# MoE-style last layer: token rows carry their own index, unselected rows are normalised early, and finished rows are scattered straight to the output

A Trainium2 kernel in Tile, reviewed for correctness before it was run.

## The reference

~~~python
import numpy as np
import jax
import jax.numpy as jnp
def _softmax(x, axis=-1):
    return jax.nn.softmax(x, axis=axis)
def _gelu(x):
    return jax.nn.gelu(x, approximate=True)
def _silu(x):
    return jax.nn.silu(x)
def _sigmoid(x):
    return jax.nn.sigmoid(x)
def _layernorm(x, axis=-1, eps=1e-05):
    m = jnp.mean(x, axis=axis, keepdims=True)
    v = jnp.var(x, axis=axis, keepdims=True)
    return (x - m) / jnp.sqrt(v + eps)
def _scatter_add(tgt, idx, src, axis=0):
    return tgt.at[idx].add(src)
def _segment_sum(src, seg, n):
    return jax.ops.segment_sum(src, seg, n)
kernel_name = 'mk_seq_postln_d2_jaxref_r4_7ae0bc'
def setup_inputs(seed: int=0):
    np.random.seed(seed)
    _w = jnp.asarray
    def _L0_attn_setup():
        import jax, jax.numpy as jnp
        import numpy as np
        B, T, C, H = (4, 1024, 512, 16)
        Dh = C // H
        def _feature_map(x):
            return jax.nn.elu(x) + 1.0
        key = jax.random.key(seed)
        ks = jax.random.split(key, 7)
        s = 0.02
        return {'x': jax.random.normal(ks[0], (B, T, C), dtype=jnp.float32), 'cos': jax.random.uniform(ks[1], (T, Dh), dtype=jnp.float32), 'sin': jax.random.uniform(ks[2], (T, Dh), dtype=jnp.float32), 'Wq': jax.random.normal(ks[3], (C, C), dtype=jnp.float32) * s, 'Wk': jax.random.normal(ks[4], (C, C), dtype=jnp.float32) * s, 'Wv': jax.random.normal(ks[5], (C, C), dtype=jnp.float32) * s, 'Wo': jax.random.normal(ks[6], (C, C), dtype=jnp.float32) * s}
    _L0_attn_in = _L0_attn_setup()
    def _L0_ffn_setup():
        import jax, jax.numpy as jnp
        import numpy as np
        _FP4_LUT = jnp.array([0.0, 0.5, 1.0, 1.5, 2.0, 3.0, 4.0, 6.0, -0.0, -0.5, -1.0, -1.5, -2.0, -3.0, -4.0, -6.0], dtype=jnp.float32)
        GROUP_SIZE = 128
        EPS = 1e-06
        def _dequant_fp4(packed_i32, scales_f16, group_size):
            out_f, in_p = packed_i32.shape
            w = packed_i32.astype(jnp.uint32)
            shifts = jnp.arange(8, dtype=jnp.uint32) * 4
            nib = w[:, :, None] >> shifts & jnp.uint32(15)
            vals = _FP4_LUT[nib.astype(jnp.int32)].reshape(out_f, in_p * 8)
            s = scales_f16.astype(jnp.float32).T
            s_full = jnp.repeat(s, group_size, axis=1)
            return vals * s_full
        key = jax.random.key(seed)
        k1, k2, k3, k4, k5 = jax.random.split(key, 5)
        B, S, H, I = (4, 512, 512, 1408)
        x = jax.random.normal(k1, (B, S, H), dtype=jnp.float32)
        gate_up_packed = jax.random.randint(k2, (2 * I, H // 8), 0, 2147483647, dtype=jnp.int32)
        gate_up_scales = jax.random.uniform(k3, (H // GROUP_SIZE, 2 * I), dtype=jnp.float32).astype(jnp.float16)
        down_packed = jax.random.randint(k4, (H, I // 8), 0, 2147483647, dtype=jnp.int32)
        down_scales = jax.random.uniform(k5, (I // GROUP_SIZE, H), dtype=jnp.float32).astype(jnp.float16)
        return {'x': x, 'gate_up_packed': gate_up_packed, 'gate_up_scales': gate_up_scales, 'down_packed': down_packed, 'down_scales': down_scales}
    _L0_ffn_in = _L0_ffn_setup()
    def _L1_attn_setup():
        import jax, jax.numpy as jnp
        import numpy as np
        from jax import lax
        B, L, H = (2, 1024, 512)
        NH = 16
        DK = H // NH
        C = 64
        EPS = 1e-05
        N_LAYER = 24
        def _gla_chunk(q, k, v, gf):
            b, Ls, dk = q.shape
            dv = v.shape[-1]
            n = Ls // C
            qc = q.reshape(b, n, C, dk).transpose(1, 0, 2, 3)
            kc = k.reshape(b, n, C, dk).transpose(1, 0, 2, 3)
            vc = v.reshape(b, n, C, dv).transpose(1, 0, 2, 3)
            gc = gf.reshape(b, n, C, dk).transpose(1, 0, 2, 3)
            Bc = jnp.cumsum(gc, axis=2)
            tril = jnp.tril(jnp.ones((C, C), bool))
            def step(S, inp):
                qh, kh, vh, Bh = inp
                Blast = Bh[:, -1, :]
                D = Bh[:, :, None, :] - Bh[:, None, :, :]
                A = jnp.einsum('bid,bjd,bijd->bij', qh, kh, jnp.exp(D))
                A = jnp.where(tril, A, 0.0)
                o_intra = jnp.einsum('bij,bjv->biv', A, vh)
                o_inter = jnp.einsum('bid,bdv->biv', qh * jnp.exp(Bh), S)
                kd = kh * jnp.exp(Blast[:, None, :] - Bh)
                S_new = S * jnp.exp(Blast)[..., None] + jnp.einsum('bjd,bjv->bdv', kd, vh)
                return (S_new, o_intra + o_inter)
            S0 = jnp.zeros((b, dk, dv), q.dtype)
            _, o = lax.scan(step, S0, (qc, kc, vc, Bc))
            return o.transpose(1, 0, 2, 3).reshape(b, Ls, dv)
        key = jax.random.key(seed)
        ks = jax.random.split(key, 7)
        std = 0.02
        return {'hidden_states': jax.random.normal(ks[0], (B, L, H), jnp.float32), 'Wq': jax.random.normal(ks[1], (DK, H), jnp.float32) * std, 'Wk': jax.random.normal(ks[2], (DK, H), jnp.float32) * std, 'Wog': jax.random.normal(ks[3], (H, H), jnp.float32) * std, 'Wig': jax.random.normal(ks[4], (H, H), jnp.float32) * std, 'Wo': jax.random.normal(ks[5], (H, H), jnp.float32) * (std / np.sqrt(2 * N_LAYER)), 'g_norm_w': jnp.ones((H,), jnp.float32)}
    _L1_attn_in = _L1_attn_setup()
    def _L1_ffn_setup():
        import jax, jax.numpy as jnp
        import numpy as np
        B, S, D, DFF = (4, 1024, 512, 2048)
        CAPACITY_FACTOR = 0.5
        K = int(CAPACITY_FACTOR * S)
        key = jax.random.key(seed)
        ks = jax.random.split(key, 5)
        hidden_states = jax.random.normal(ks[0], (B, S, D), dtype=jnp.float32)
        router_weight = jax.random.normal(ks[1], (D,), dtype=jnp.float32) * 0.02
        router_bias = jnp.zeros((1,), dtype=jnp.float32)
        w1 = jax.random.normal(ks[2], (D, DFF), dtype=jnp.float32) * (1.0 / np.sqrt(D))
        b1 = jnp.zeros((DFF,), dtype=jnp.float32)
        w2 = jax.random.normal(ks[3], (DFF, D), dtype=jnp.float32) * (1.0 / np.sqrt(DFF))
        b2 = jnp.zeros((D,), dtype=jnp.float32)
        return {'hidden_states': hidden_states, 'router_weight': router_weight, 'router_bias': router_bias, 'w1': w1, 'b1': b1, 'w2': w2, 'b2': b2}
    _L1_ffn_in = _L1_ffn_setup()
    _d = {'L0_attn_x': _L0_attn_in['x'], 'L0_attn_cos': _L0_attn_in['cos'], 'L0_attn_sin': _L0_attn_in['sin'], 'L0_attn_Wq': _L0_attn_in['Wq'], 'L0_attn_Wk': _L0_attn_in['Wk'], 'L0_attn_Wv': _L0_attn_in['Wv'], 'L0_attn_Wo': _L0_attn_in['Wo'], 'L0_ffn_gate_up_packed': _L0_ffn_in['gate_up_packed'], 'L0_ffn_gate_up_scales': _L0_ffn_in['gate_up_scales'], 'L0_ffn_down_packed': _L0_ffn_in['down_packed'], 'L0_ffn_down_scales': _L0_ffn_in['down_scales'], 'L1_attn_Wq': _L1_attn_in['Wq'], 'L1_attn_Wk': _L1_attn_in['Wk'], 'L1_attn_Wog': _L1_attn_in['Wog'], 'L1_attn_Wig': _L1_attn_in['Wig'], 'L1_attn_Wo': _L1_attn_in['Wo'], 'L1_attn_g_norm_w': _L1_attn_in['g_norm_w'], 'L1_ffn_router_weight': _L1_ffn_in['router_weight'], 'L1_ffn_router_bias': _L1_ffn_in['router_bias'], 'L1_ffn_w1': _L1_ffn_in['w1'], 'L1_ffn_b1': _L1_ffn_in['b1'], 'L1_ffn_w2': _L1_ffn_in['w2'], 'L1_ffn_b2': _L1_ffn_in['b2']}
    _x0 = _d['L0_attn_x']
    _d['L0_attn_x'] = jax.random.normal(jax.random.fold_in(jax.random.key(seed), 1), (2, 1024, 512), dtype=_x0.dtype)
    del _x0
    return _d
def reference(L0_attn_x, L0_attn_cos, L0_attn_sin, L0_attn_Wq, L0_attn_Wk, L0_attn_Wv, L0_attn_Wo, L0_ffn_gate_up_packed, L0_ffn_gate_up_scales, L0_ffn_down_packed, L0_ffn_down_scales, L1_attn_Wq, L1_attn_Wk, L1_attn_Wog, L1_attn_Wig, L1_attn_Wo, L1_attn_g_norm_w, L1_ffn_router_weight, L1_ffn_router_bias, L1_ffn_w1, L1_ffn_b1, L1_ffn_w2, L1_ffn_b2):
    def _L0_attn_ref(x, cos, sin, Wq, Wk, Wv, Wo):
        import jax, jax.numpy as jnp
        import numpy as np
        B, T, C, H = (4, 1024, 512, 16)
        Dh = C // H
        def _feature_map(x):
            return jax.nn.elu(x) + 1.0
        b, t, c = x.shape
        h, dh = (H, c // H)
        def proj(W):
            y = jnp.einsum('btc,oc->bto', x, W)
            return y.reshape(b, t, h, dh).transpose(0, 2, 1, 3)
        q = _feature_map(proj(Wq))
        k = _feature_map(proj(Wk))
        v = proj(Wv)
        kv = jnp.einsum('bhtd,bhte->bhde', k, v)
        z = 1.0 / (jnp.einsum('bhtd,bhd->bht', q, k.sum(axis=2)) + 1e-06)
        out = jnp.einsum('bhtd,bhde,bht->bhte', q, kv, z)
        out = out.transpose(0, 2, 1, 3).reshape(b, t, c)
        return jnp.einsum('btc,oc->bto', out, Wo)
    def _L0_ffn_ref(x, gate_up_packed, gate_up_scales, down_packed, down_scales):
        import jax, jax.numpy as jnp
        import numpy as np
        _FP4_LUT = jnp.array([0.0, 0.5, 1.0, 1.5, 2.0, 3.0, 4.0, 6.0, -0.0, -0.5, -1.0, -1.5, -2.0, -3.0, -4.0, -6.0], dtype=jnp.float32)
        GROUP_SIZE = 128
        EPS = 1e-06
        def _dequant_fp4(packed_i32, scales_f16, group_size):
            out_f, in_p = packed_i32.shape
            w = packed_i32.astype(jnp.uint32)
            shifts = jnp.arange(8, dtype=jnp.uint32) * 4
            nib = w[:, :, None] >> shifts & jnp.uint32(15)
            vals = _FP4_LUT[nib.astype(jnp.int32)].reshape(out_f, in_p * 8)
            s = scales_f16.astype(jnp.float32).T
            s_full = jnp.repeat(s, group_size, axis=1)
            return vals * s_full
        I = gate_up_packed.shape[0] // 2
        w_gu = _dequant_fp4(gate_up_packed, gate_up_scales, GROUP_SIZE)
        w_down = _dequant_fp4(down_packed, down_scales, GROUP_SIZE)
        gate_up = jnp.einsum('bsh,oh->bso', x, w_gu)
        gate, up = (gate_up[..., :I], gate_up[..., I:])
        h = jax.nn.silu(gate) * up
        y = jnp.einsum('bsi,hi->bsh', h, w_down)
        rms = jnp.sqrt(jnp.mean(y * y, axis=-1, keepdims=True) + EPS)
        return y / rms
    def _L1_attn_ref(hidden_states, Wq, Wk, Wog, Wig, Wo, g_norm_w):
        import jax, jax.numpy as jnp
        import numpy as np
        from jax import lax
        B, L, H = (2, 1024, 512)
        NH = 16
        DK = H // NH
        C = 64
        EPS = 1e-05
        N_LAYER = 24
        def _gla_chunk(q, k, v, gf):
            b, Ls, dk = q.shape
            dv = v.shape[-1]
            n = Ls // C
            qc = q.reshape(b, n, C, dk).transpose(1, 0, 2, 3)
            kc = k.reshape(b, n, C, dk).transpose(1, 0, 2, 3)
            vc = v.reshape(b, n, C, dv).transpose(1, 0, 2, 3)
            gc = gf.reshape(b, n, C, dk).transpose(1, 0, 2, 3)
            Bc = jnp.cumsum(gc, axis=2)
            tril = jnp.tril(jnp.ones((C, C), bool))
            def step(S, inp):
                qh, kh, vh, Bh = inp
                Blast = Bh[:, -1, :]
                D = Bh[:, :, None, :] - Bh[:, None, :, :]
                A = jnp.einsum('bid,bjd,bijd->bij', qh, kh, jnp.exp(D))
                A = jnp.where(tril, A, 0.0)
                o_intra = jnp.einsum('bij,bjv->biv', A, vh)
                o_inter = jnp.einsum('bid,bdv->biv', qh * jnp.exp(Bh), S)
                kd = kh * jnp.exp(Blast[:, None, :] - Bh)
                S_new = S * jnp.exp(Blast)[..., None] + jnp.einsum('bjd,bjv->bdv', kd, vh)
                return (S_new, o_intra + o_inter)
            S0 = jnp.zeros((b, dk, dv), q.dtype)
            _, o = lax.scan(step, S0, (qc, kc, vc, Bc))
            return o.transpose(1, 0, 2, 3).reshape(b, Ls, dv)
        x = hidden_states
        q = jax.nn.softmax(x @ Wq.T, axis=-1)
        k = jax.nn.sigmoid(x @ Wk.T)
        v = x
        gf = jax.nn.log_sigmoid(-k)
        o = _gla_chunk(q, k, v, gf)
        go = o @ Wog.T + x @ Wig.T
        on = o * lax.rsqrt(jnp.mean(o * o, axis=-1, keepdims=True) + EPS) * g_norm_w
        o = on * (go * jax.nn.sigmoid(go))
        return o @ Wo.T
    def _L1_ffn_ref(hidden_states, router_weight, router_bias, w1, b1, w2, b2):
        import jax, jax.numpy as jnp
        import numpy as np
        B, S, D, DFF = (4, 1024, 512, 2048)
        CAPACITY_FACTOR = 0.5
        K = int(CAPACITY_FACTOR * S)
        b, s, d = hidden_states.shape
        scores = jnp.einsum('bsd,d->bs', hidden_states, router_weight) + router_bias[0]
        top_scores, indices = jax.lax.top_k(scores, K)
        weights = jax.nn.sigmoid(top_scores)
        selected = jnp.take_along_axis(hidden_states, indices[:, :, None], axis=1)
        h = jax.nn.gelu(jnp.einsum('bkd,df->bkf', selected, w1) + b1)
        processed = jnp.einsum('bkf,fd->bkd', h, w2) + b2
        weighted = processed * weights[:, :, None]
        flat = hidden_states.reshape(b * s, d)
        flat_idx = (indices + jnp.arange(b)[:, None] * s).reshape(-1)
        out = flat.at[flat_idx].add(weighted.reshape(b * K, d))
        return out.reshape(b, s, d)
    x = L0_attn_x
    x = _layernorm(x + _L0_attn_ref(x, L0_attn_cos, L0_attn_sin, L0_attn_Wq, L0_attn_Wk, L0_attn_Wv, L0_attn_Wo), axis=-1)
    x = _layernorm(x + _L0_ffn_ref(x, L0_ffn_gate_up_packed, L0_ffn_gate_up_scales, L0_ffn_down_packed, L0_ffn_down_scales), axis=-1)
    x = _layernorm(x + _L1_attn_ref(x, L1_attn_Wq, L1_attn_Wk, L1_attn_Wog, L1_attn_Wig, L1_attn_Wo, L1_attn_g_norm_w), axis=-1)
    x = _layernorm(x + _L1_ffn_ref(x, L1_ffn_router_weight, L1_ffn_router_bias, L1_ffn_w1, L1_ffn_b1, L1_ffn_w2, L1_ffn_b2), axis=-1)
    return x
_drawn_inputs = setup_inputs
def setup_inputs(seed=0):
    import zlib
    import numpy as np
    out = dict(_drawn_inputs(seed))
    spreads = {'L1_attn_g_norm_w': (1.0, 0.6), 'L1_ffn_b1': (0.0, 0.542), 'L1_ffn_b2': (0.0, 0.365)}
    factors = {'L0_attn_Wq': 8.0,
     'L0_attn_Wk': 8.0,
     'L0_attn_Wv': 6.115,
     'L0_attn_Wo': 6.081,
     'L1_attn_Wq': 8.0,
     'L1_attn_Wk': 8.0,
     'L1_attn_Wog': 4.808,
     'L1_attn_Wig': 2.831}
    for name, (base, spread) in spreads.items():
        noise = np.random.default_rng([zlib.crc32(name.encode()), seed]).standard_normal(out[name].shape)
        drawn = base * np.exp(spread * noise) if base else spread * noise
        out[name] = jnp.asarray(drawn.astype(out[name].dtype))
    for name, factor in factors.items():
        out[name] = (out[name] * factor).astype(out[name].dtype)
    return out
~~~

## The kernel before

This version passed the check below.

~~~python
from contextlib import ExitStack
import numpy as np
import concourse.bass as bass
import concourse.tile as tile
from concourse import mybir
from concourse._compat import with_exitstack
F32 = mybir.dt.float32
F32R = mybir.dt.float32r
F16 = mybir.dt.float16
BF16 = mybir.dt.bfloat16
I32 = mybir.dt.int32
AF = mybir.ActivationFunctionType
ALU = mybir.AluOpType
AX = mybir.AxisListType
PSUM = bass.MemoryType.PSUM
DRAM = bass.MemoryType.DRAM
P = 128
B, T, C = 2, 1024, 512
NB = 4
KC = C // P
I_FF = 1408
NI = I_FF // P
DFF = 2048
NF = DFF // P
TOPK = 512
CH = 64
FG = 2 * NI
CODE = -(1 << 31) + 0x0E000000
UNIT = 2.0**14
def _constants():
    t = np.arange(P)
    tt, ii = t[:, None], t[None, :]
    same = (tt // CH) == (ii // CH)
    mid = (ii // CH) * CH + CH // 2 - 1
    e1 = np.where(same & (tt > mid) & (tt <= ii), 1.0, 0.0)
    e1 -= np.where(same & (tt > ii) & (tt <= mid), 1.0, 0.0)
    e2 = np.where(ii < CH, (tt > ii) & (tt < CH), (tt >= CH) & (tt <= ii)) * 1.0
    e3 = (tt <= ii) * 1.0
    parts = {
        "ident": np.eye(P),
        "cm": -np.concatenate([e1, -e1, e2, e3], axis=1),
        "suf": -1.0 * (tt > ii),
        "caus": same & (tt <= ii),
        "tril": ii < tt,
        "heads": np.concatenate([(tt // 32) == (ii // 32), (tt // 32) == np.arange(4)[None, :]], axis=1),
        "one": np.ones((P, 1)),
        "eps5": np.full((P, 1), 1e-5),
        "eps6": np.full((P, 1), 1e-6),
        "eps5q": np.full((P, 1), 1e-5 / 4),
    }
    at, n = {}, 0
    for name, a in parts.items():
        at[name] = (n, a.shape[1])
        n += a.shape[1]
    table = np.concatenate([np.asarray(a, np.float32) for a in parts.values()], axis=1)
    shift = (28 - 4 * (t % 8)).astype(np.int32)[:, None]
    return table, at, shift
_TABLE, _AT, _SHIFT = _constants()
@with_exitstack
def body(ctx: ExitStack, tc: tile.TileContext, a: dict, out: bass.AP):
    nc = tc.nc
    cpool = ctx.enter_context(tc.tile_pool(name="const", bufs=1))
    xpool = ctx.enter_context(tc.tile_pool(name="x", bufs=1))
    xtp = ctx.enter_context(tc.tile_pool(name="xT", bufs=3))
    wpool = ctx.enter_context(tc.tile_pool(name="w", bufs=1))
    sp = ctx.enter_context(tc.tile_pool(name="small", bufs=3))
    pmm = ctx.enter_context(tc.tile_pool(name="pmm", bufs=4, space=PSUM))
    pacc = ctx.enter_context(tc.tile_pool(name="pacc", bufs=4, space=PSUM))
    dram = ctx.enter_context(tc.tile_pool(name="dram", bufs=1, space=DRAM))
    def mm_bank(name):
        return pmm.tile([P, 512], F32, tag="mm", name=name)
    def acc_bank(name):
        return pacc.tile([P, 512], F32, tag="acc", name=name)
    table = cpool.tile([P, _TABLE.shape[1]], F32, name="table")
    nc.scalar.dma_start(out=table, in_=a["table"])
    def const(name):
        at, n = _AT[name]
        return table[:, at : at + n]
    ident = const("ident")
    wa0 = wpool.tile([P, 4, KC, C], F32, tag="A", name="wa0")
    Wq, Wk, Wv, Wo = (wa0[:, i] for i in range(4))
    x_t = [xpool.tile([P, 4, C], F32, tag=f"x{i}", name=f"x{i}") for i in range(NB)]
    def load_w(dst, name):
        nc.sync.dma_start(out=dst, in_=a[name].rearrange("(k p) o -> p k o", p=P))
    def load_xT(blk):
        t = xtp.tile([P, KC, 512], F32, tag="xT", name=f"x0T{blk}")
        nc.sync.dma_start(
            out=t, in_=a["xT"][:, blk * 512 : (blk + 1) * 512].rearrange("(k p) t -> p k t", p=P)
        )
        return t
    load_w(Wk, "WkT")
    xT = {0: load_xT(0)}
    load_w(Wv, "WvT")
    xT[1] = load_xT(1)
    load_w(Wq, "WqT")
    load_w(Wo, "WoT")
    for blk in range(NB):
        nc.scalar.dma_start(
            out=x_t[blk], in_=a["x"][blk * 512 : (blk + 1) * 512, :].rearrange("(c p) d -> p c d", p=P)
        )
    shift = cpool.tile([P, 1], I32, name="shift")
    nc.scalar.dma_start(out=shift, in_=a["shift"])
    gw = cpool.tile([P, KC], F32, name="gw")
    nc.scalar.dma_start(out=gw, in_=a["gw"])
    b1 = cpool.tile([P, NF], F32, name="b1")
    nc.scalar.dma_start(out=b1, in_=a["b1"])
    rw = cpool.tile([P, C], F32, name="rw")
    nc.scalar.dma_start(out=rw, in_=a["rw"].to_broadcast([P, C]))
    b2 = cpool.tile([P, C], F32, name="b2")
    nc.scalar.dma_start(out=b2, in_=a["b2"].to_broadcast([P, C]))
    rb = cpool.tile([P, 1], F32, name="rb")
    nc.scalar.dma_start(out=rb, in_=a["rb"].to_broadcast([P, 1]))
    wqk = cpool.tile([P, KC, 64], F32, name="wqk")
    nc.scalar.dma_start(out=wqk[:, :, 0:32], in_=a["W1qT"].rearrange("(k p) o -> p k o", p=P))
    nc.scalar.dma_start(out=wqk[:, :, 32:64], in_=a["W1kT"].rearrange("(k p) o -> p k o", p=P))
    def layernorm(x, mv, eps="eps5"):
        n = x.shape[1]
        rs = sp.tile([P, 4], F32, tag="rs", name="rs")
        nc.scalar.activation(rs[:, :n], mv[:, :, 1], AF.Sqrt, bias=const(eps))
        nc.vector.reciprocal(rs[:, :n], rs[:, :n])
        for i in range(n):
            nc.vector.tensor_scalar(x[:, i], x[:, i], mv[:, i, 0:1], rs[:, i : i + 1], ALU.subtract, ALU.mult)
    def row_stats(mv, x):
        st = sp.tile([P, 6], F32, tag="st", name="st")
        nc.vector.bn_stats(st, x)
        nc.vector.bn_aggr(mv, st)
    def transposed(x, name):
        pt = mm_bank(name)
        for k in range(KC):
            nc.tensor.transpose(pt[:, k * P : (k + 1) * P], x[:, k * P : (k + 1) * P], ident)
        return pt
    def transpose_block(blk, name):
        t = xtp.tile([P, KC, 512], F32, tag="xT", name=name)
        for i in range(4):
            pt = transposed(x_t[blk][:, i], f"{name}p")
            nc.scalar.copy(t[:, :, i * P : (i + 1) * P], pt.rearrange("p (k t) -> p k t", k=KC))
        return t
    def split_block(blk, name, pool):
        hi = xtp.tile([P, KC, 512], F32R, tag="xT", name=f"{name}h")
        lo = pool.tile([P, KC, 512], F32R, tag="lo", name=f"{name}l")
        for i in range(4):
            pt = transposed(x_t[blk][:, i], f"{name}p").rearrange("p (k t) -> p k t", k=KC)
            cut = slice(i * P, (i + 1) * P)
            nc.scalar.copy(hi[:, :, cut], pt)
            nc.vector.tensor_sub(lo[:, :, cut], pt, hi[:, :, cut].bitcast(F32))
        return hi, lo
    def project(ps, lhs, w, start=True, stop=True):
        for k in range(KC):
            nc.tensor.matmul(ps, lhs[:, k], w[:, k], start=start and k == 0, stop=stop and k == KC - 1)
    fp4 = ctx.enter_context(ExitStack())
    wfp4 = fp4.enter_context(tc.tile_pool(name="wfp4", bufs=1))
    wgu = wfp4.tile([P, KC, 2 * I_FF], F32R, name="wgu")
    wdn = wfp4.tile([P, NI, C], F32, name="wdn")
    gus = wfp4.tile([KC * FG, P], F16, name="gus")
    nc.scalar.dma_start(out=gus, in_=a["gus"].rearrange("k (f p) -> (k f) p", p=P))
    s1 = ctx.enter_context(ExitStack())
    wk = s1.enter_context(tc.tile_pool(name="s1", bufs=2))
    dq = s1.enter_context(tc.tile_pool(name="dq", bufs=2))
    def unpack(dst, packed, scales, n):
        pk = dq.tile([P, 704], I32, tag="pk", name="pk")[:, :n]
        src = bass.AP(packed.tensor, packed.offset, [packed.ap[0], (0, 8), packed.ap[1]])
        nc.sync.dma_start(out=pk, in_=src)
        nc.vector.tensor_scalar(pk, pk, shift, 3, ALU.logical_shift_left, ALU.arith_shift_right)
        nc.vector.tensor_scalar(pk, pk, CODE, None, ALU.bitwise_and)
        half = pk.bitcast(F16).rearrange("p (n two) -> p n two", two=2)[:, :, 1]
        if scales is None:
            nc.gpsimd.tensor_scalar(dst, half, UNIT, None, ALU.mult)
        else:
            sc = dq.tile([P, C], F16, tag="sc", name="sc")[:, :n]
            nc.sync.dma_start(out=sc, in_=scales.to_broadcast([P, n]))
            nc.vector.scalar_tensor_tensor(dst, half, UNIT, sc, ALU.mult, ALU.mult)
    def unpacking():
        n = 704
        for j in range(2 * I_FF // n):
            cut = slice(j * n, (j + 1) * n)
            for g in range(KC):
                yield wgu[:, g, cut], a["gu"][16 * g : 16 * (g + 1), cut], None, n
        for g in range(NI):
            yield wdn[:, g], a["dn"][16 * g : 16 * (g + 1), :], a["dns"][g : g + 1, :], C
    to_unpack = unpacking()
    def unpack_some(n):
        for _ in range(n):
            job = next(to_unpack, None)
            if job is not None:
                unpack(*job)
    def elu1(dst, ps):
        e = wk.tile([P, C], F32, tag="e", name="e")
        nc.vector.tensor_scalar_min(e, ps, 0.0)
        nc.scalar.activation(e, e, AF.Exp)
        nc.vector.scalar_tensor_tensor(dst, ps, 0.0, e, ALU.max, ALU.add)
    for b in range(B):
        kv = [acc_bank(f"kv{b}_{c}") for c in range(KC)]
        pending = None
        def add_kv(i, k, v):
            for c in range(KC):
                nc.tensor.matmul(
                    kv[c][:, : P + 1], k[:, c * P : (c + 1) * P], v[:, c], start=i == 0, stop=i == 7
                )
        for i in range(8):
            lhs = xT[2 * b + i // 4][:, :, (i % 4) * P : (i % 4 + 1) * P]
            kp, vp = mm_bank("kp"), mm_bank("vp")
            project(kp, lhs, Wk)
            project(vp, lhs, Wv)
            if pending is not None:
                add_kv(*pending)
            k = wk.tile([P, C], F32, tag="k", name="k")
            elu1(k, kp)
            v = wk.tile([P, KC, P + 1], F32, tag="v", name="v")
            nc.gpsimd.memset(v[:, :, P : P + 1], 1.0)
            nc.scalar.copy(v[:, :, :P], vp.rearrange("p (c e) -> p c e", c=KC))
            pending = (i, k, v)
            unpack_some(1)
        add_kv(*pending)
        kvm = wk.tile([P, KC, P + 4], F32, tag="kvm", name="kvm", bufs=1)
        heads = const("heads")
        for c in range(KC):
            nc.vector.tensor_mul(kvm[:, c, :P], kv[c][:, :P], heads[:, :P])
            nc.vector.tensor_scalar_mul(kvm[:, c, P:], heads[:, P:], kv[c][:, P : P + 1])
        for j in range(2):
            blk = 2 * b + j
            qT = []
            for c in range(KC):
                qp = mm_bank("qp")
                for k in range(KC):
                    nc.tensor.matmul(
                        qp, Wq[:, k, c * P : (c + 1) * P], xT[blk][:, k], start=k == 0, stop=k == KC - 1
                    )
                q = wk.tile([P, 512], F32, tag="q", name="q", bufs=4)
                elu1(q, qp)
                qT.append(q)
            if blk < 2:
                xT[blk + 2] = load_xT(blk + 2)
            mv = sp.tile([P, 4, 2], F32, tag="mv", name="mv")
            for i in range(4):
                oz = wk.tile([P, KC, 4, 32], F32, tag="oz", name="oz")
                for h in range(2):
                    num = mm_bank("num")[:, : 2 * (P + 4)].rearrange("p (c e) -> p c e", c=2)
                    for c in range(2):
                        nc.tensor.matmul(
                            num[:, c], qT[2 * h + c][:, i * P : (i + 1) * P], kvm[:, 2 * h + c], start=True, stop=True
                        )
                    z = sp.tile([P, 2, 4], F32, tag="z", name="z")
                    nc.vector.tensor_scalar_add(z, num[:, :, P:], 1e-6)
                    nc.vector.reciprocal(z, z)
                    nc.vector.tensor_mul(
                        oz[:, 2 * h : 2 * h + 2],
                        num[:, :, :P].rearrange("p c (h e) -> p c h e", h=4),
                        z.unsqueeze(3).to_broadcast([P, 2, 4, 32]),
                    )
                pt = transposed(oz.rearrange("p c h e -> p (c h e)"), "ozT")
                oT = wk.tile([P, KC, P], F32, tag="oT", name="oT")
                nc.scalar.copy(oT.rearrange("p k t -> p (k t)"), pt)
                ao = acc_bank("ao")
                project(ao, oT, Wo)
                x = x_t[blk][:, i]
                nc.vector.tensor_add(x, ao, x)
                row_stats(mv[:, i], x)
                unpack_some(1)
            layernorm(x_t[blk], mv)
    unpack_some(1000)
    s1.close()
    w1 = wpool.tile([P, KC, DFF], F32, tag="A", name="w1")
    nc.sync.dma_start(out=w1, in_=a["w1"].rearrange("(k p) f -> p k f", p=P))
    with tc.tile_pool(name="s2", bufs=2) as wk2:
        sg = wk2.tile([KC * FG, P], F32, name="sg", bufs=1)
        nc.vector.tensor_copy(sg, gus)
        pg = mm_bank("pg")
        nc.tensor.transpose(pg[:, : KC * FG], sg, ident[: KC * FG, : KC * FG])
        scale = wk2.tile([P, KC * FG], F32, name="scale", bufs=1)
        nc.scalar.copy(scale, pg[:, : KC * FG])
        def scaled_sum(f, parts, name):
            acc = wk2.tile([P, 512], F32, tag=name, name=name)
            for k in range(KC):
                ps = mm_bank(f"{name}p")
                for x in parts:
                    nc.tensor.matmul(
                        ps, wgu[:, k, f * P : (f + 1) * P], x[:, k], start=x is parts[0], stop=x is parts[1]
                    )
                s = scale[:, k * FG + f : k * FG + f + 1]
                if k == 0:
                    nc.scalar.activation(acc, ps, AF.Copy, scale=s)
                else:
                    nc.vector.scalar_tensor_tensor(acc, ps, s, acc, ALU.mult, ALU.add)
            return acc
        for blk in range(NB):
            parts = split_block(blk, "x1T", wk2)
            yp = [acc_bank(f"yp{i}") for i in range(4)]
            pending = None
            def add_y(f, h, part):
                for i in part:
                    nc.tensor.matmul(yp[i], h[:, i * P : (i + 1) * P], wdn[:, f], start=f == 0, stop=f == NI - 1)
            for f in range(NI):
                gate = scaled_sum(f, parts, "gate")
                if pending is not None:
                    add_y(*pending, (0, 1))
                up = scaled_sum(NI + f, parts, "up")
                if pending is not None:
                    add_y(*pending, (2, 3))
                g = wk2.tile([P, 512], F32, tag="g", name="g")
                nc.scalar.activation(g, gate, AF.Silu)
                h = wk2.tile([P, 512], F32, tag="h2", name="h", bufs=3)
                nc.vector.tensor_mul(h, up, g)
                pending = (f, h)
            add_y(*pending, range(4))
            ms = sp.tile([P, 4], F32, tag="ms", name="ms")
            for i in range(4):
                sq = wk2.tile([P, C], F32, tag="sq", name="sq")
                nc.scalar.activation(sq, yp[i], AF.Square, accum_out=ms[:, i : i + 1])
            nc.scalar.activation(ms, ms, AF.Sqrt, bias=const("eps6"), scale=1.0 / C)
            nc.vector.reciprocal(ms, ms)
            mv = sp.tile([P, 4, 2], F32, tag="mv", name="mv")
            for i in range(4):
                x = x_t[blk][:, i]
                nc.vector.scalar_tensor_tensor(x, yp[i], ms[:, i : i + 1], x, ALU.mult, ALU.add)
                row_stats(mv[:, i], x)
            layernorm(x_t[blk], mv)
    fp4.close()
    w34 = ctx.enter_context(tc.tile_pool(name="w34", bufs=1))
    wa1 = w34.tile([P, 3, KC, C], F32, name="wa1")
    for i, name in enumerate(("WogT", "WigT", "W1oT")):
        load_w(wa1[:, i], name)
    Wog, Wig, W1o = (wa1[:, i] for i in range(3))
    w2 = w34.tile([P, NF, C], F32, name="w2")
    nc.sync.dma_start(out=w2, in_=a["w2"].rearrange("(f p) d -> p f d", p=P))
    picked = [dram.tile([TOPK, C], F32, name=f"picked{b}") for b in range(B)]
    processed = [dram.tile([TOPK, C], F32, name=f"processed{b}") for b in range(B)]
    score = [cpool.tile([P, 8], F32, name=f"score{b}") for b in range(B)]
    index = [cpool.tile([P, 8], I32, name=f"index{b}") for b in range(B)]
    weight = [cpool.tile([P, 8], F32, name=f"weight{b}") for b in range(B)]
    def gla(b, wk):
        xT = [transpose_block(2 * b + g, "x2T") for g in range(2)]
        lp = mm_bank("lp")
        for i in range(8):
            for k in range(KC):
                nc.tensor.matmul(
                    lp[:, i * 64 : (i + 1) * 64],
                    xT[i // 4][:, k, (i % 4) * P : (i % 4 + 1) * P],
                    wqk[:, k],
                    start=k == 0,
                    stop=k == KC - 1,
                )
        lg = lp.rearrange("p (i d) -> p i d", d=64)
        q = wk.tile([P, 8, 32], F32, tag="q3", name="q3", bufs=1)
        k = wk.tile([P, 8, 32], F32, tag="k3", name="k3", bufs=1)
        l = wk.tile([P, 8, 32], F32, tag="l3", name="l3", bufs=1)
        red = sp.tile([P, 8], F32, tag="red", name="red")
        nc.vector.tensor_reduce(red, lg[:, :, :32], AX.X, ALU.max)
        nc.vector.tensor_sub(q, lg[:, :, :32], red.unsqueeze(2).to_broadcast([P, 8, 32]))
        nc.scalar.activation(k, lg[:, :, 32:], AF.Sigmoid)
        nc.scalar.activation(q, q, AF.Exp)
        nc.scalar.activation(l, k, AF.Exp)
        nc.scalar.activation(l, l, AF.Ln, bias=const("one"))
        den = sp.tile([P, 8], F32, tag="den", name="den")
        nc.vector.tensor_reduce(den, q, AX.X, ALU.add)
        nc.vector.reciprocal(den, den)
        nc.vector.tensor_mul(q, q, den.unsqueeze(2).to_broadcast([P, 8, 32]))
        ep = mm_bank("ep")
        nc.tensor.matmul(ep[:, :256], const("suf"), l.rearrange("p i d -> p (i d)"), start=True, stop=True)
        ks = wk.tile([P, 8, 32], F32, tag="ks", name="ks", bufs=1)
        nc.scalar.activation(ks.rearrange("p i d -> p (i d)"), ep[:, :256], AF.Exp)
        nc.vector.tensor_mul(ks, ks, k)
        kd = wk.tile([P, 8, 4, 32], F32, tag="kd", name="kd", bufs=1)
        nc.gpsimd.tensor_copy(kd, ks.unsqueeze(2).to_broadcast([P, 8, 4, 32]))
        l4 = wk.tile([P, 8, 4, 32], F32, tag="l4", name="l4", bufs=1)
        nc.gpsimd.tensor_copy(l4, l.unsqueeze(2).to_broadcast([P, 8, 4, 32]))
        dp = mm_bank("dp")
        for i in range(8):
            nc.tensor.matmul(
                dp[:, i : i + 1], l4[:, i].rearrange("p r d -> p (r d)"), const("one"), start=True, stop=True
            )
        decay = sp.tile([P, 8], F32, tag="decay", name="decay")
        nc.scalar.activation(decay, dp[:, :8], AF.Exp, scale=-1.0)
        S = None
        for g in range(2):
            blk = 2 * b + g
            part = slice(4 * g, 4 * g + 4)
            def flat(x):
                return x[:, part].rearrange("p i d -> p (i d)")
            cp = mm_bank("cp")
            nc.tensor.matmul(cp, flat(l), const("cm"), start=True, stop=True)
            ex = wk.tile([P, 512], F32, tag="ex", name="ex")
            nc.scalar.activation(ex, cp, AF.Exp)
            tp = mm_bank("tp")
            nc.tensor.transpose(tp[:, :P], flat(q), ident)
            nc.tensor.transpose(tp[:, P : 2 * P], flat(k), ident)
            qp, kp = tp[:, :P], tp[:, P : 2 * P]
            qm = wk.tile([P, P], F32, tag="qm", name="qm")
            km = wk.tile([P, P], F32, tag="km", name="km")
            qk = wk.tile([P, P], F32, tag="qk", name="qk")
            qi = wk.tile([P, P], F32, tag="qi", name="qi")
            nc.vector.tensor_mul(qm, qp, ex[:, :P])
            nc.vector.tensor_mul(km, kp, ex[:, P : 2 * P])
            nc.vector.tensor_mul(qk[:, :CH], kp[:, :CH], ex[:, 256 : 256 + CH])
            nc.vector.tensor_mul(qk[:, CH:], qp[:, CH:], ex[:, 256 + CH : 384])
            nc.vector.tensor_mul(qi, qp, ex[:, 384:])
            o = wk.tile([P, 4, C], F32, tag="o", name="o", bufs=1)
            ms = sp.tile([P, 4], F32, tag="ms", name="ms3")
            for i in range(4):
                t = 4 * g + i
                v = x_t[blk][:, i]
                rows = slice(32 * i, 32 * i + 32)
                sc = mm_bank("sc")
                nc.tensor.matmul(sc[:, :P], km[rows], qm[rows], start=True, stop=True)
                nc.tensor.matmul(sc[:CH, P : P + CH], qk[rows, :CH], qk[rows, CH:], start=True, stop=True)
                A = wk.tile([P, P], F32, tag="A3", name="A3")
                nc.vector.tensor_mul(A, sc[:, :P], const("caus"))
                nc.vector.tensor_copy(A[:CH, CH:], sc[:CH, P : P + CH])
                op = acc_bank("op")
                if S is not None:
                    nc.tensor.matmul(op, qi[rows], S[rows], start=True, stop=False)
                nc.tensor.matmul(op, A, v, start=S is None, stop=True)
                if t < 7:
                    up = mm_bank("up3")
                    nc.tensor.matmul(up, kd[:, t].rearrange("p r d -> p (r d)"), v, start=True, stop=True)
                    Sn = wk.tile([P, C], F32, tag="S", name="S")
                    if S is None:
                        nc.vector.tensor_copy(Sn, up)
                    else:
                        nc.vector.scalar_tensor_tensor(Sn, S, decay[:, t : t + 1], up, ALU.mult, ALU.add)
                    S = Sn
                nc.scalar.copy(o[:, i], op)
                sq = wk.tile([P, C], F32, tag="sq3", name="sq3")
                nc.scalar.activation(sq, op, AF.Square, accum_out=ms[:, i : i + 1])
            nc.scalar.activation(ms, ms, AF.Sqrt, bias=const("eps5"), scale=1.0 / C)
            nc.vector.reciprocal(ms, ms)
            mv = sp.tile([P, 4, 2], F32, tag="mv", name="mv")
            for i in range(4):
                pt = transposed(o[:, i], "oT3")
                oT = wk.tile([P, KC, P], F32, tag="oT3", name="oT3")
                nc.scalar.copy(oT.rearrange("p k t -> p (k t)"), pt)
                go = acc_bank("go")
                project(go, xT[g][:, :, i * P : (i + 1) * P], Wig, stop=False)
                project(go, oT, Wog, start=False)
                u = wk.tile([P, C], F32, tag="u", name="u")
                nc.scalar.activation(u, go, AF.Silu)
                nc.vector.scalar_tensor_tensor(u, o[:, i], ms[:, i : i + 1], u, ALU.mult, ALU.mult)
                pt = transposed(u, "uT")
                uT = wk.tile([P, KC, P], F32, tag="uT", name="uT")
                nc.vector.tensor_mul(
                    uT, pt.rearrange("p (k t) -> p k t", k=KC), gw.unsqueeze(2).to_broadcast([P, KC, P])
                )
                ao = acc_bank("ao3")
                project(ao, uT, W1o)
                x = x_t[blk][:, i]
                nc.vector.tensor_add(x, ao, x)
                row_stats(mv[:, i], x)
            layernorm(x_t[blk], mv)
            for i in range(4):
                sq = wk.tile([P, C], F32, tag="sq3", name="sq3")
                nc.vector.scalar_tensor_tensor(
                    sq, x_t[blk][:, i], 1.0, rw, ALU.mult, ALU.mult,
                    accum_out=score[b][:, 4 * g + i : 4 * g + i + 1],
                )
        nc.vector.tensor_scalar_add(score[b], score[b], rb)
    def route(b, wk):
        s = score[b]
        row = wk.tile([P, T], F32, tag="row", name="row", bufs=1)
        for h in range(2):
            rp = mm_bank("rp")
            for i in range(4):
                col = s[:, 4 * h + i : 4 * h + i + 1]
                nc.tensor.transpose(rp[:, i * P : (i + 1) * P], col.to_broadcast([P, P]), ident)
            nc.scalar.copy(row[:, h * 512 : (h + 1) * 512], rp)
        cnt = wk.tile([P, 8, 3], F32, tag="cnt", name="cnt", bufs=1)
        nc.gpsimd.memset(cnt, 0.0)
        for i in range(8):
            col = s[:, i : i + 1]
            cmp = wk.tile([P, T], BF16, tag="sq3", name="cmp")
            if i:
                nc.vector.tensor_scalar(
                    cmp[:, : i * P], row[:, : i * P], col, None, ALU.is_ge, ALU.add, accum_out=cnt[:, i, 0:1]
                )
            nc.vector.tensor_scalar(
                cmp[:, i * P :], row[:, i * P :], col, None, ALU.is_gt, ALU.add, accum_out=cnt[:, i, 1:2]
            )
            nc.vector.scalar_tensor_tensor(
                cmp[:, :P], row[:, i * P : (i + 1) * P], col, const("tril"), ALU.is_equal, ALU.mult,
                accum_out=cnt[:, i, 2:3],
            )
        rank = sp.tile([P, 8], F32, tag="rank", name="rank")
        nc.vector.tensor_reduce(rank, cnt, AX.X, ALU.add)
        nc.vector.tensor_copy(index[b], rank)
        nc.scalar.activation(weight[b], s, AF.Sigmoid)
        nc.vector.tensor_scalar_mul(weight[b], weight[b], 0.5)
        nc.vector.scalar_tensor_tensor(weight[b], rank, float(TOPK), weight[b], ALU.is_lt, ALU.mult)
        for i in range(8):
            nc.gpsimd.indirect_dma_start(
                out=picked[b][:, :],
                out_offset=bass.IndirectOffsetOnAxis(ap=index[b][:, i : i + 1], axis=0),
                in_=x_t[2 * b + i // 4][:, i % 4],
                in_offset=None,
                bounds_check=TOPK - 1,
                oob_is_err=False,
            )
    def ffn(b, wk):
        xs = wk.tile([P, 4, C], F32, tag="o", name="xs", bufs=1)
        nc.sync.dma_start(out=xs, in_=picked[b].rearrange("(c p) d -> p c d", p=P))
        xsT = xtp.tile([P, KC, 512], F32, tag="xT", name="xsT")
        for i in range(4):
            pt = transposed(xs[:, i], "xsTp")
            nc.scalar.copy(xsT[:, :, i * P : (i + 1) * P], pt.rearrange("p (k t) -> p k t", k=KC))
        yp = [acc_bank(f"zp{i}") for i in range(4)]
        pending = None
        def add_y(f, h):
            for i in range(4):
                nc.tensor.matmul(yp[i], h[:, i * P : (i + 1) * P], w2[:, f], start=f == 0, stop=f == NF - 1)
        for f in range(NF):
            hp = mm_bank("hp")
            for k in range(KC):
                nc.tensor.matmul(hp, w1[:, k, f * P : (f + 1) * P], xsT[:, k], start=k == 0, stop=k == KC - 1)
            if pending is not None:
                add_y(*pending)
            h = wk.tile([P, 512], F32, tag="u", name="h4")
            nc.scalar.activation(h, hp, AF.Gelu_apprx_tanh, bias=b1[:, f : f + 1])
            pending = (f, h)
        add_y(*pending)
        for i in range(4):
            y = wk.tile([P, C], F32, tag="uT", name="y")
            nc.vector.tensor_add(y, yp[i], b2)
            nc.sync.dma_start(out=processed[b][i * P : (i + 1) * P, :], in_=y)
    def combine(b, wk):
        for g in range(2):
            blk = 2 * b + g
            mv = sp.tile([P, 4, 2], F32, tag="mv", name="mv")
            for i in range(4):
                t = 4 * g + i
                y = wk.tile([P, C], F32, tag="oT3", name="back")
                nc.gpsimd.memset(y, 0.0)
                nc.gpsimd.indirect_dma_start(
                    out=y[:, :],
                    out_offset=None,
                    in_=processed[b][:, :],
                    in_offset=bass.IndirectOffsetOnAxis(ap=index[b][:, t : t + 1], axis=0),
                    bounds_check=TOPK - 1,
                    oob_is_err=False,
                )
                x = x_t[blk][:, i]
                nc.vector.scalar_tensor_tensor(x, y, weight[b][:, t : t + 1], x, ALU.mult, ALU.add)
                row_stats(mv[:, i], x)
            layernorm(x_t[blk], mv, "eps5q")
            nc.sync.dma_start(
                out=out[blk * 512 : (blk + 1) * 512, :].rearrange("(c p) d -> p c d", p=P), in_=x_t[blk]
            )
    with tc.tile_pool(name="s34", bufs=2) as wk:
        for b in range(B):
            gla(b, wk)
            route(b, wk)
        for b in range(B):
            ffn(b, wk)
            combine(b, wk)
def kernel(**inputs):
    import concourse.bacc as bacc
    from concourse.bass_utils import run_bass_kernel_spmd
    def get(name):
        return np.asarray(inputs[name])
    def turned(name):
        return np.ascontiguousarray(get(name).T)
    x = get("L0_attn_x").reshape(B * T, C)
    arrays = {
        "x": np.ascontiguousarray(x),
        "xT": np.ascontiguousarray(x.T),
        "WqT": turned("L0_attn_Wq"),
        "WkT": turned("L0_attn_Wk"),
        "WvT": turned("L0_attn_Wv"),
        "WoT": turned("L0_attn_Wo"),
        "gu": turned("L0_ffn_gate_up_packed"),
        "gus": np.ascontiguousarray(get("L0_ffn_gate_up_scales")),
        "dn": turned("L0_ffn_down_packed"),
        "dns": np.ascontiguousarray(get("L0_ffn_down_scales")),
        "W1qT": turned("L1_attn_Wq"),
        "W1kT": turned("L1_attn_Wk"),
        "WogT": turned("L1_attn_Wog"),
        "WigT": turned("L1_attn_Wig"),
        "W1oT": turned("L1_attn_Wo"),
        "gw": np.ascontiguousarray(get("L1_attn_g_norm_w").reshape(KC, P).T),
        "rw": get("L1_ffn_router_weight").reshape(1, C),
        "rb": get("L1_ffn_router_bias").reshape(1, 1),
        "w1": np.ascontiguousarray(get("L1_ffn_w1")),
        "b1": np.ascontiguousarray(get("L1_ffn_b1").reshape(NF, P).T),
        "w2": np.ascontiguousarray(get("L1_ffn_w2")),
        "b2": get("L1_ffn_b2").reshape(1, C),
        "table": _TABLE,
        "shift": _SHIFT,
    }
    nc = bacc.Bacc("TRN2", target_bir_lowering=False, num_devices=1)
    aps = {
        name: nc.dram_tensor(f"in_{name}", v.shape, mybir.dt.from_np(v.dtype), kind="ExternalInput").ap()
        for name, v in arrays.items()
    }
    out = nc.dram_tensor("out", (B * T, C), F32, kind="ExternalOutput").ap()
    with tile.TileContext(nc) as tc:
        body(tc, aps, out)
    r = run_bass_kernel_spmd(nc, [{f"in_{name}": v for name, v in arrays.items()}], core_ids=[0])
    return r.results[0]["out"].reshape(B, T, C)
~~~

## The change

The change removes the DRAM round trip of the expert output and the gather that followed it. Each token row is widened to `ROW` columns and carries its global row number, so a picked row still knows its place after routing. `ffn` recomputes the router weight on the picked rows, adds the weighted expert output and bias in SBUF, normalises, and scatters the rows to `out`. The plain layernorm of all rows is written from inside the matmul loop in `unpicked`, and a two-deep `pending` list keeps TensorE ahead of the Gelu.

~~~diff
--- before.py
+++ after.py
@@ -22,8 +22,9 @@
 NI = I_FF // P
 DFF = 2048
 NF = DFF // P
 TOPK = 512
+ROW = C + 8
 CH = 64
 FG = 2 * NI
 CODE = -(1 << 31) + 0x0E000000
 UNIT = 2.0**14
@@ -43,8 +44,9 @@
         "caus": same & (tt <= ii),
         "tril": ii < tt,
         "heads": np.concatenate([(tt // 32) == (ii // 32), (tt // 32) == np.arange(4)[None, :]], axis=1),
         "one": np.ones((P, 1)),
+        "place": tt + P * np.arange(4 * NB)[None, :],
         "eps5": np.full((P, 1), 1e-5),
         "eps6": np.full((P, 1), 1e-6),
         "eps5q": np.full((P, 1), 1e-5 / 4),
     }
@@ -78,9 +80,14 @@
         return table[:, at : at + n]
     ident = const("ident")
     wa0 = wpool.tile([P, 4, KC, C], F32, tag="A", name="wa0")
     Wq, Wk, Wv, Wo = (wa0[:, i] for i in range(4))
-    x_t = [xpool.tile([P, 4, C], F32, tag=f"x{i}", name=f"x{i}") for i in range(NB)]
+    x_row = [xpool.tile([P, 4, ROW], F32, tag=f"x{i}", name=f"x{i}") for i in range(NB)]
+    x_t = [x[:, :, :C] for x in x_row]
+    for blk in range(NB):
+        nc.gpsimd.tensor_copy(
+            x_row[blk][:, :, C : C + 1], const("place")[:, 4 * blk : 4 * blk + 4].unsqueeze(2)
+        )
     def load_w(dst, name):
         nc.sync.dma_start(out=dst, in_=a[name].rearrange("(k p) o -> p k o", p=P))
     def load_xT(blk):
         t = xtp.tile([P, KC, 512], F32, tag="xT", name=f"x0T{blk}")
@@ -321,13 +328,11 @@
         load_w(wa1[:, i], name)
     Wog, Wig, W1o = (wa1[:, i] for i in range(3))
     w2 = w34.tile([P, NF, C], F32, name="w2")
     nc.sync.dma_start(out=w2, in_=a["w2"].rearrange("(f p) d -> p f d", p=P))
-    picked = [dram.tile([TOPK, C], F32, name=f"picked{b}") for b in range(B)]
-    processed = [dram.tile([TOPK, C], F32, name=f"processed{b}") for b in range(B)]
+    picked = [dram.tile([TOPK, ROW], F32, name=f"picked{b}") for b in range(B)]
     score = [cpool.tile([P, 8], F32, name=f"score{b}") for b in range(B)]
     index = [cpool.tile([P, 8], I32, name=f"index{b}") for b in range(B)]
-    weight = [cpool.tile([P, 8], F32, name=f"weight{b}") for b in range(B)]
     def gla(b, wk):
         xT = [transpose_block(2 * b + g, "x2T") for g in range(2)]
         lp = mm_bank("lp")
         for i in range(8):
@@ -479,76 +484,88 @@
             )
         rank = sp.tile([P, 8], F32, tag="rank", name="rank")
         nc.vector.tensor_reduce(rank, cnt, AX.X, ALU.add)
         nc.vector.tensor_copy(index[b], rank)
-        nc.scalar.activation(weight[b], s, AF.Sigmoid)
-        nc.vector.tensor_scalar_mul(weight[b], weight[b], 0.5)
-        nc.vector.scalar_tensor_tensor(weight[b], rank, float(TOPK), weight[b], ALU.is_lt, ALU.mult)
         for i in range(8):
             nc.gpsimd.indirect_dma_start(
                 out=picked[b][:, :],
                 out_offset=bass.IndirectOffsetOnAxis(ap=index[b][:, i : i + 1], axis=0),
-                in_=x_t[2 * b + i // 4][:, i % 4],
+                in_=x_row[2 * b + i // 4][:, i % 4],
                 in_offset=None,
                 bounds_check=TOPK - 1,
                 oob_is_err=False,
             )
+    def unpicked(b, wk):
+        for g in range(2):
+            blk = 2 * b + g
+            mv = sp.tile([P, 4, 2], F32, tag="mv", name="mv")
+            for i in range(4):
+                row_stats(mv[:, i], x_t[blk][:, i])
+            layernorm(x_t[blk], mv, "eps5q")
+            nc.sync.dma_start(
+                out=out[blk * 512 : (blk + 1) * 512, :].rearrange("(c p) d -> p c d", p=P), in_=x_t[blk]
+            )
     def ffn(b, wk):
-        xs = wk.tile([P, 4, C], F32, tag="o", name="xs", bufs=1)
+        xs = wk.tile([P, 4, ROW], F32, tag="o", name="xs", bufs=1)
         nc.sync.dma_start(out=xs, in_=picked[b].rearrange("(c p) d -> p c d", p=P))
         xsT = xtp.tile([P, KC, 512], F32, tag="xT", name="xsT")
         for i in range(4):
             pt = transposed(xs[:, i], "xsTp")
             nc.scalar.copy(xsT[:, :, i * P : (i + 1) * P], pt.rearrange("p (k t) -> p k t", k=KC))
         yp = [acc_bank(f"zp{i}") for i in range(4)]
-        pending = None
-        def add_y(f, h):
-            for i in range(4):
-                nc.tensor.matmul(yp[i], h[:, i * P : (i + 1) * P], w2[:, f], start=f == 0, stop=f == NF - 1)
+        place = sp.tile([P, 4], I32, tag="place", name="place")
+        weight = sp.tile([P, 4], F32, tag="weight", name="weight")
+        pending = []
+        def add_y(i, f, h):
+            nc.tensor.matmul(yp[i], h[:, i * P : (i + 1) * P], w2[:, f], start=f == 0, stop=f == NF - 1)
         for f in range(NF):
             hp = mm_bank("hp")
             for k in range(KC):
                 nc.tensor.matmul(hp, w1[:, k, f * P : (f + 1) * P], xsT[:, k], start=k == 0, stop=k == KC - 1)
-            if pending is not None:
-                add_y(*pending)
-            h = wk.tile([P, 512], F32, tag="u", name="h4")
+            if len(pending) == 2:
+                for i in range(4):
+                    add_y(i, *pending[0])
+                pending.pop(0)
+            h = wk.tile([P, 512], F32, tag="u", name="h4", bufs=3)
             nc.scalar.activation(h, hp, AF.Gelu_apprx_tanh, bias=b1[:, f : f + 1])
-            pending = (f, h)
-        add_y(*pending)
+            pending.append((f, h))
+            if f == 4:
+                nc.vector.tensor_copy(place, xs[:, :, C])
+                for i in range(4):
+                    sq = wk.tile([P, C], F32, tag="sq3", name="sq3")
+                    nc.vector.scalar_tensor_tensor(
+                        sq, xs[:, i, :C], 1.0, rw, ALU.mult, ALU.mult, accum_out=weight[:, i : i + 1]
+                    )
+                nc.vector.tensor_scalar(weight, weight, rb, 0.5, ALU.add, ALU.mult)
+                nc.scalar.activation(weight, weight, AF.Tanh)
+                nc.vector.tensor_scalar(weight, weight, 0.25, 0.25, ALU.mult, ALU.add)
+                for i in range(4):
+                    x = xs[:, i, :C]
+                    nc.vector.scalar_tensor_tensor(x, b2, weight[:, i : i + 1], x, ALU.mult, ALU.add)
+            if f == 8:
+                unpicked(b, wk)
         for i in range(4):
-            y = wk.tile([P, C], F32, tag="uT", name="y")
-            nc.vector.tensor_add(y, yp[i], b2)
-            nc.sync.dma_start(out=processed[b][i * P : (i + 1) * P, :], in_=y)
-    def combine(b, wk):
-        for g in range(2):
-            blk = 2 * b + g
-            mv = sp.tile([P, 4, 2], F32, tag="mv", name="mv")
-            for i in range(4):
-                t = 4 * g + i
-                y = wk.tile([P, C], F32, tag="oT3", name="back")
-                nc.gpsimd.memset(y, 0.0)
-                nc.gpsimd.indirect_dma_start(
-                    out=y[:, :],
-                    out_offset=None,
-                    in_=processed[b][:, :],
-                    in_offset=bass.IndirectOffsetOnAxis(ap=index[b][:, t : t + 1], axis=0),
-                    bounds_check=TOPK - 1,
-                    oob_is_err=False,
-                )
-                x = x_t[blk][:, i]
-                nc.vector.scalar_tensor_tensor(x, y, weight[b][:, t : t + 1], x, ALU.mult, ALU.add)
-                row_stats(mv[:, i], x)
-            layernorm(x_t[blk], mv, "eps5q")
-            nc.sync.dma_start(
-                out=out[blk * 512 : (blk + 1) * 512, :].rearrange("(c p) d -> p c d", p=P), in_=x_t[blk]
+            for f, h in pending:
+                add_y(i, f, h)
+            x = xs[:, i, :C]
+            nc.vector.scalar_tensor_tensor(x, yp[i], weight[:, i : i + 1], x, ALU.mult, ALU.add)
+            mv = sp.tile([P, 1, 2], F32, tag="mv4", name="mv4")
+            row_stats(mv[:, 0], x)
+            layernorm(xs[:, i : i + 1, :C], mv, "eps5q")
+            nc.gpsimd.indirect_dma_start(
+                out=out[:, :],
+                out_offset=bass.IndirectOffsetOnAxis(ap=place[:, i : i + 1], axis=0),
+                in_=xs[:, i, :C],
+                in_offset=None,
+                bounds_check=B * T - 1,
+                oob_is_err=False,
             )
     with tc.tile_pool(name="s34", bufs=2) as wk:
         for b in range(B):
             gla(b, wk)
             route(b, wk)
         for b in range(B):
             ffn(b, wk)
-            combine(b, wk)
 def kernel(**inputs):
     import concourse.bacc as bacc
     from concourse.bass_utils import run_bass_kernel_spmd
     def get(name):
~~~

## The check

The check is the build for the chip, then a run in the instruction-level simulator with its race detector on. The run must end, and the outputs must be finite and agree with the reference within bounds. The ways it can end:

A. it passes
B. a data race: two accesses to the same memory (SBUF, PSUM or DRAM) that nothing orders, a PSUM bank conflict among them
C. a semaphore race: a wait that different increments can meet, or an increment or clear that is not ordered with a wait and can change what the wait sees
D. deadlock or hang: instructions wait on each other for ever, whether the build finds the cycle, the simulator stops, or the run times out
E. NaN or inf turns up in an output or on the way
F. wrong values: finite, but they differ from the reference by more than the check allows
G. a read of memory that was never written or still holds another tile's data, or an access out of bounds
H. the build refuses the kernel: no space, an operand or instruction that the hardware rules do not allow, or a check of the builder such as low-precision accumulation
I. the chip stops the program with an error

## The review, before the run

**SBUF space, the largest risk.** The peak is the last phase, with `const`, `x`, `xT`, `w`, `small`, `w34` and `s34` all open. The figures are bytes per partition, padded to 32, for the old kernel.

- `const`: table 1160 columns = 4640, `rw` and `b2` 4096, `wqk` 1024, `score`/`index`/`weight` 192, the rest 160. Total 10112.
- `x` 32768, `xT` 3 × 8192 = 24576, `w` 32768, `small` 9 tags × 3 × 32 = 864.
- `w34`: `wa1` 24576 + `w2` 32768 = 57344.
- `s34`: `q3`/`k3`/`l3`/`ks` 4096, `kd` and `l4` 8192, `ex` 4096, `qm`/`km`/`qk`/`qi` 4096, `o` 8192, `A3` 1024. `S`, `sq3`, `oT3`, `u` and `uT` take 4096 each, `row` 4096, `cnt` 96. Total 54368.

The sum is 212800. The Trainium skill's SBUF page leaves about 208 KiB (212992) of the 224 KiB after the descriptor scratch. The old kernel therefore fits with at most 192 bytes spare.

The change adds the following:

- `x_row` at `[P, 4, ROW]` adds 4 × 128 = 512.
- `xs` at `[P, 4, ROW]` raises tag `o` by 128.
- The new tags `place`, `weight` and `mv4` in `small` add 3 × 3 × 32 = 288.
- `tag="u", name="h4", bufs=3` adds a third slot of 2048.
- In `const`, 16 `place` columns add 64 and the two removed `weight` tiles return 64.

Nothing in `s34` disappears. `uT` and `oT3` lose `y` and `back` but are still allocated by `gla`. The new total is 215776, about 2784 over. Even if the third `u` slot is not honoured (tag `u` is first used with the default 2), the other 928 bytes exceed the 192 spare.

The earlier phases still fit: about 208256 with `s1` and `dq`, and about 209504 with `s2`.

**Unwritten columns.** Only `x_row[blk][:, :, C : C + 1]` is filled, and the x load covers `:C`. Columns C+1 to C+7 are never written, yet `in_=x_row[2 * b + i // 4][:, i % 4]` sends all 520 to `picked`, and `xs` loads them back. No arithmetic reads them, because every use is `:C`, column C, or a transpose of the first 512. A simulator that judges DMA payloads would object to the NaN fill.

**Order on `out`.** `unpicked` writes every row of a batch through the sync queue, then the scatters overwrite the picked rows through gpsimd. Correctness needs the scatter after the plain store. The skill's DMA page says nothing orders two DMAs except a completion wait. `out` is a raw DRAM tensor rather than a pool tile, so this rests on Tile tracking its accesses. It is the second-weakest place.

**Checked and found safe.**
- In-place layernorm in `unpicked` follows the scatter that reads the same `x_row` tile; Tile tracks that WAR.
- `xs` is changed at `f == 4`, after its four transposes were issued.
- `pending`: steps f = 2 to 15 add pieces 0 to 13 and the tail adds 14 and 15. Start and stop each occur once per bank, and the four `yp` banks match `pacc` bufs=4.
- `h4`: two live plus one being written fits three slots, and two would not deadlock.
- Row numbers: `tt + P * blk_col` reaches 2047, exact in fp32; `place` converts to I32, and the bounds check is 2047.
- Ranks are unique, so all 512 rows of `picked` are written.
- Weight: 0.25·tanh(z/2) + 0.25 = 0.5·sigmoid(z). With `eps5q` this equals the layernorm of 2x + w·y, and `b2` is scaled by the same weight.
- An unselected row, LN(2x) with eps, equals LN(x) with eps/4.
- The strided `x_t` views keep shape `[P, 4, C]`, so `layernorm` and the DMAs accept them.

Least trusted: the allocation of `s34` on top of the widened `x` pool.

A 15%, B 9%, C 1%, D 1%, E 10%, F 3%, G 5%, H 55%, I 1%.

Forecast: H.

## The result

The version was refused by the build.

~~~text
AssertionError: In a pool, same tags must have the same bufs, align_bytes and offset, but bufs 3 != 2 or align_bytes 32 != 32 or offset None != None for u
  line 609, in kernel: body(tc, aps, out)
  line 567, in body: ffn(b, wk)
  line 528, in ffn: h = wk.tile([P, 512], F32, tag="u", name="h4", bufs=3)
~~~

## The repair

A later version passed the same check. Against the failing version:

~~~diff
--- before.py
+++ after.py
@@ -23,7 +23,7 @@
 DFF = 2048
 NF = DFF // P
 TOPK = 512
-ROW = C + 8
+ROW = C + 4
 CH = 64
 FG = 2 * NI
 CODE = -(1 << 31) + 0x0E000000
@@ -85,7 +85,7 @@
     x_t = [x[:, :, :C] for x in x_row]
     for blk in range(NB):
         nc.gpsimd.tensor_copy(
-            x_row[blk][:, :, C : C + 1], const("place")[:, 4 * blk : 4 * blk + 4].unsqueeze(2)
+            x_row[blk][:, :, C:], const("place")[:, 4 * blk : 4 * blk + 4].unsqueeze(2).to_broadcast([P, 4, ROW - C])
         )
     def load_w(dst, name):
         nc.sync.dma_start(out=dst, in_=a[name].rearrange("(k p) o -> p k o", p=P))
@@ -383,7 +383,7 @@
                 return x[:, part].rearrange("p i d -> p (i d)")
             cp = mm_bank("cp")
             nc.tensor.matmul(cp, flat(l), const("cm"), start=True, stop=True)
-            ex = wk.tile([P, 512], F32, tag="ex", name="ex")
+            ex = wk.tile([P, 512], F32, tag="ex", name="ex", bufs=1)
             nc.scalar.activation(ex, cp, AF.Exp)
             tp = mm_bank("tp")
             nc.tensor.transpose(tp[:, :P], flat(q), ident)
@@ -525,7 +525,7 @@
                 for i in range(4):
                     add_y(i, *pending[0])
                 pending.pop(0)
-            h = wk.tile([P, 512], F32, tag="u", name="h4", bufs=3)
+            h = wk.tile([P, 512], F32, tag=("u", "uT")[f % 2], name="h4")
             nc.scalar.activation(h, hp, AF.Gelu_apprx_tanh, bias=b1[:, f : f + 1])
             pending.append((f, h))
             if f == 4:
~~~

## Which parts matter

Each of these was run through the same check:

- the repair without its part at lines 26 to 26 (from `ROW = C + 8`) of the failing version: passed the check
- only the part of the repair at lines 528 to 528 (from `h = wk.tile([P, 512], F32, tag="u", name="h4", bufs=3)`) of the failing version: was refused by the build ("ValueError: Not enough space for pool "s34" with 53.21875 kb per partition, max_allocated=0 in MemoryType.SB. There was 52.34375 kb per partition left /   Pool allocated at kernel.py:562 /   line 609, in kernel: body(tc, aps, out)")
- the repair without its part at lines 88 to 88 (from `x_row[blk][:, :, C : C + 1], const("place")[:, 4 * blk : 4 * blk + 4].`) of the failing version: read memory that it had not written, or went out of bounds ("RuntimeError: Attempt to read data for sbuf tensor x0_81 (id: 8) accessed memory that's partially uninitialized")
- the repair without its part at lines 386 to 386 (from `ex = wk.tile([P, 512], F32, tag="ex", name="ex")`) of the failing version: was refused by the build ("ValueError: Not enough space for pool "s34" with 53.15625 kb per partition, max_allocated=0 in MemoryType.SB. There was 52.59375 kb per partition left /   Pool allocated at kernel.py:562 /   line 609, in kernel: body(tc, aps, out)")
- only the part of the repair at lines 26 to 26 (from `ROW = C + 8`) of the failing version: was refused by the build, as before
- only the part of the repair at lines 88 to 88 (from `x_row[blk][:, :, C : C + 1], const("place")[:, 4 * blk : 4 * blk + 4].`) of the failing version: was refused by the build, as before

## Why

**The fault.** The pool `s34` is opened with `bufs=2`. `gla` makes the first tile of tag `u` in it, with that default: `u = wk.tile([P, C], F32, tag="u", name="u")`. The change makes `ffn` ask for the same tag with another count: `h = wk.tile([P, 512], F32, tag="u", name="h4", bufs=3)`. A tag is one group of slots in a pool, so it can have only one count, and the builder checks this at the `tile()` call.

`body` traces `gla` and `route` for both batches first, so `u` already stands at 2. The first `ffn` then reaches its first `h`, in trip `f == 0`, and the assertion reports `bufs 3 != 2 ... for u`. Shape and dtype play no part.

**Two faults behind it.** The assertion stopped the build before either could show.

- *Space.* With only line 528 repaired, the build refuses `s34`: 53.21875 kb (54496 bytes) needed, 52.34375 kb (53600) left, so 896 bytes short. The need is the old 54368 plus 128 for the wider `xs` in tag `o`. By count, the space left fell by 800: 512 for four wider `x_row` tiles and 288 for the tags `place`, `weight` and `mv4`. By this count the old pool fitted with 32 bytes to spare.
- *Unwritten columns.* Of the columns from C on, only `x_row[blk][:, :, C : C + 1]` was filled, while `route` sends whole rows with `in_=x_row[2 * b + i // 4][:, i % 4]`. Without the repair of line 88 the run stops on `x0_81` as partially uninitialized. The message names no instruction. That scatter is the only access in the code that reads past column C of these tiles.

**The repair, part by part.**

- Line 528 removes the reported fault: `tag=("u", "uT")[f % 2]` with the default count. Both tags already exist in `gla` at 2048 bytes per slot, and `ffn` no longer uses `uT` for `y`. `h4` gets four slots at no cost, enough for two pending pieces and one being written. This is a cure, but alone it is not enough, as the space refusal shows.
- Line 386, `ex` with `bufs=1`, gives back 2048 bytes. Without it the build still refuses: 53.15625 kb needed, 52.59375 kb left, 576 bytes short. With it the need falls to 52384 against 53856.
- Line 88 fills every column from C on by a broadcast. Without it the run fails, so it is needed. It makes the bytes defined; no arithmetic uses the extra columns.
- Line 26, `ROW = C + 4`, is not needed: the repair passed without it. It saves 64 bytes in `o` and 256 in the `x` pool, while `ex` alone suffices (52448 against 53600).

**Other ways out, not run.** Dropping `bufs=3` would also satisfy the assertion. Two slots should not deadlock, since `add_y` for trip f−2 is issued before trip f writes `h`. Line 88 and a saving such as that of line 386 would still be needed. Raising `u` to 3 in `gla` would cost 2048 bytes and cancel what `ex` gave back.

The evidence does not settle how fast any of these variants runs.

## On a chip

The build refuses the kernel, so nothing reaches a chip; the tag rule belongs to the builder's slot bookkeeping, not to the hardware. Of the faults behind it, the missing space is real in that the Trainium skill's SBUF page leaves about 208 KiB per partition. By the code, the unwritten columns would only carry bytes that no arithmetic reads.

## The review in hindsight

The forecast H was right, but by another cause than the one that struck first. The review saw both counts and passed over the conflict: "Even if the third `u` slot is not honoured (tag `u` is first used with the default 2)". It weighed the third slot as granted or as not honoured, and did not name a refusal of the differing count. It then listed "two live plus one being written fits three slots" as safe, which is right about lifetimes but takes the three slots as granted.

The code hinted at the rule. Tag `o` is shared by `gla` and `ffn`, and both uses state `bufs=1`. The old kernel's other counts that differ from the default, such as `kvm`, `q` and `h2`, each stand on a tag used at one place only.

The space argument was sound and a run confirmed it behind the assertion. The pool's need of 54368 + 128 equals the tool's 53.21875 kb exactly. The shortage with two slots was 896 bytes, where the review's figures give 736, because its figures leave the pool 160 bytes more than the tool reports.

The unwritten columns were found too, with the exact line that reads them. The simulator does object to them, so "A simulator that judges DMA payloads would object" deserved more weight than a conditional.

## What to carry to other kernels

When a tile takes over a tag that another function already uses in the same pool, compare its `bufs` with every other use of that tag; a differing count is refused at the `tile()` call. If more slots are wanted, count the bytes as well, or borrow a second tag of the same size that is already allocated, after checking that its own tiles are finished with by then. When a row is widened to carry extra fields, fill every column that a DMA of the whole row will read, and add up the pools again, because a few hundred bytes can exceed what is left.
